# A change to a kernel

A Trainium2 kernel in raw Bass. Each change is traced through the code before it is run; then its result is given, and at the end why.

## The inputs

From the reference program:

~~~python
kernel_name = 'mk_decoder_preln_d1_seqx_r8_b0f0e4'
~~~

The reference program's inputs, by name, type and shape:

~~~text
x: float32 [64, 64, 128]
ctx_1024: float32 [64, 64, 128]
L0_attn_Wv: float32 [128, 128]
L0_attn_bv: float32 [128]
L0_attn_Wo: float32 [128, 128]
L0_attn_bo: float32 [128]
L0_ffn_router_w: float32 [7, 128]
L0_ffn_routing_bias: float32 [7]
L0_ffn_sw1: float32 [352, 128]
L0_ffn_sw2: float32 [128, 352]
L0_ffn_sw3: float32 [352, 128]
L0_ffn_ew1: float32 [7, 352, 128]
L0_ffn_ew2: float32 [7, 128, 352]
L0_ffn_ew3: float32 [7, 352, 128]
~~~

## The kernel

This version passes the check below. Parts that the changes do not touch are left out, as marked.

~~~python
from contextlib import ExitStack
import concourse.bass as bass
from concourse import mybir
P = 128
D = 128
S = 64
B = 64
H = 16
DK = D // H
NB = P // S
U = B // NB
G = 2
HG = H // G
HP = H // 2
E = 7
NE = E + 1
I = 352
NTOK = B * S
CH = 3
LAST = I - (CH - 1) * P
SLOTS = (NTOK + E * (P - 1)) // P
ROW = 2 * D + 2
WT, TOK = 2 * D, 2 * D + 1
VW = 2 * NB * (DK + 1)
VALL = 384
NOWHERE = 1.0e6
EPS = 1e-5
KNEE = 8.0
Q_KNEE = 1.0 + 2.718281828459045 ** -KNEE
F32 = mybir.dt.float32
I32 = mybir.dt.int32
ALU = mybir.AluOpType
ACT = mybir.ActivationFunctionType
AX = mybir.AxisListType
def build(nc, x, ctxk, ctxv, wv, bv, wo, bo, rw, rb, wup, wdn, ident, hmask, tri, small, tokens, out):
    ctx = ExitStack()
    with ctx:
        def sb(name, shape, dt=F32):
            return ctx.enter_context(nc.sbuf_tensor(name, shape, dt))
        sems = {}
        def sem(name):
            if name not in sems:
                sems[name] = ctx.enter_context(nc.semaphore(name))
            return sems[name]
        early = sb("early", [P, 3 * U * D])
        x_all = early[:, 0:U * D].rearrange("p (u d) -> p u d", u=U)
# ... lines 47 to 49 left out
        h_all = sb("h_all", [P, U, D])
        hT_all = sb("hT_all", [P, U, D])
# ... lines 52 to 55 left out
        rw_sb = sb("rw_sb", [P, E])
        bv_sb = sb("bv_sb", [P, D])
        bo_sb = sb("bo_sb", [P, D])
        rb_sb = sb("rb_sb", [P, E])
        id_sb = sb("id_sb", [P, P])
# ... lines 61 to 73 left out
        xn = {k: sb(f"xn_{k}", [P, D]) for k in "psx"}
        xnT = sb("xnT", [P, D])
        pn = sb("pn", [P, D])
# ... lines 77 to 79 left out
        v_bd = {k: [sb(f"v_bd_{k}{i}", [P, VALL]) for i in range(2)] for k in "sx"}
# ... lines 81 to 84 left out
        on = {k: sb(f"on_{k}", [P, HP, 2, DK]) for k in "sx"}
        orow = sb("orow", [P, D])
        onT = sb("onT", [P, D])
        att = sb("att", [P, D])
        hT = sb("hT", [P, D])
        logits = sb("logits", [P, U, E])
        bank = [ctx.enter_context(nc.psum_tensor(f"bank{i}", [P, 512], F32)) for i in range(8)]
# ... lines 92 to 94 left out
        ps_qT, ps_oT, ps_wo = (bank[7][:, i * P:(i + 1) * P] for i in range(3))
        ps_hT = bank[4][:, 0:P]
        ps_r = bank[5][:, 0:E]
# ... lines 98 to 106 left out
        ps_up = [bank[2], bank[3]]
        ps_gT = [bank[4], bank[5]]
        ps_y = [bank[6][:, 0:D], bank[7][:, 0:D]]
        ps_fhT = [bank[6][:, D:2 * D], bank[7][:, D:2 * D]]
        rt = {n: sb(f"rt_{n}", [P, U, E]) for n in ("l", "cl", "q", "pr", "t", "ml", "key", "eq", "oh")}
        r1 = {n: sb(f"r1_{n}", [P, U]) for n in ("max", "win", "p", "tw", "rtw", "c1", "pos")}
        meta = sb("meta", [P, U, 2])
# ... lines 114 to 119 left out
        ps_tot = bank[1][:, 0:E * U]
        load = lambda eng, dst, src, name: eng.dma_start(dst, src).then_inc(sem(name), 16)
        def at(unit):
            return unit + 1
        def steps(eng, body, n, head, tail):
            for t in range(head):
                body(t, t % 2)
            with eng.Fori(0, (n - head - tail) // 2) as i:
                for k in range(2):
                    body(i * 2 + (head + k), (head + k) % 2)
            for t in range(n - tail, n):
                body(t, t % 2)
        DELAY = {"p": 0, "s": 1, "w": 2, "x": 3, "r": 4}
        A_STEPS, A_PEEL, A_LOOP_END = U + 4, 6, U
        def phase_a(eng, body):
            def one(t, par, fixed):
                u = {k: t - d for k, d in DELAY.items()}
                parity = {k: (par - d) % 2 for k, d in DELAY.items()}
                live = lambda k, off=0: not fixed or 0 <= u[k] + off < U
                body(u, parity, live)
            for t in range(A_PEEL):
                one(t, t % 2, True)
            with eng.Fori(0, (A_LOOP_END - A_PEEL) // 2) as i:
                for k in range(2):
                    one(i * 2 + (A_PEEL + k), k % 2, False)
            for t in range(A_LOOP_END, A_STEPS):
                one(t, t % 2, True)
        def wait_apart(eng, name, value):
            value = value if isinstance(value, int) else eng.snap(eng.to_reg(value))
            eng.wait_ge(sem("ready"), 1)
            eng.wait_ge(sem(name), value)
        def early_unit(u):
            return isinstance(u, int) and u < 2
        def first_unit(u):
            return isinstance(u, int) and u < 1
        block = ctx.enter_context(nc.Block())
        o_dram = nc.dram_tensor("attention_out", (U, NB, H, S, DK), F32, kind="Internal").ap()
        o_rows = o_dram.rearrange("u b h q d -> (u b h q d)").rearrange("(u p c) -> u p c", p=P, c=D)
        hs_dram = nc.dram_tensor("sorted_rows", (SLOTS * P, ROW), F32, kind="Internal").ap()
# ... lines 159 to 184 left out
            def body(u, par, live):
                if live("s"):
                    sp.wait_ge(sem("s_on"), at(u["s"]))
                    for b in range(NB):
                        load(sp, o_dram[u["s"], b, :, :, :].rearrange("h q d -> q h d"),
                             on["s"][S * b:S * (b + 1), :, :, :].rearrange("p a c d -> p (a c) d"), "s_out")
                    sp.wait_ge(sem("s_out"), 16 * NB * at(u["s"]))
                    if not first_unit(u["s"]):
                        sp.wait_ge(sem("s_oT"), at(u["s"]) - 1)
                    load(sp, orow[:], o_rows[u["s"], :, :], "w_rows")
# ... lines 195 to 203 left out
        N_SMALL = 16 * 11
        ones_in_v = lambda v, h2: v[S * h2:S * (h2 + 1), 0:HP * VW].rearrange(
            "p (a b c d) -> p a b c d", a=HP, b=NB, c=2)[:, :, :, h2, DK:DK + 1]
        def v_slots(v, h2):
            return v[S * h2:S * (h2 + 1), 0:HP * VW].rearrange(
                "p (a b c d) -> p a b c d", a=HP, b=NB, c=2)[:, :, :, h2, 0:DK]
        @block.gpsimd
        def _(pool):
# ... lines 212 to 221 left out
            for k in "sx":
                for i in range(2):
                    for h2 in range(2):
                        nc.gpsimd.memset(ones_in_v(v_bd[k][i], h2), 1.0).then_inc(sem("v_ones"), 1)
            pool.wait_ge(sem("v_ones"), 8)
            pool.wait_ge(sem("ready"), 1)
            pool.wait_ge(sem("l_small"), N_SMALL)
            pool.wait_ge(sem("l_ctx"), 32)
            def rstd(k, u):
                pool.wait_ge(sem(f"{k}_ve"), at(u))
                nc.gpsimd.tensor_tensor(rs[k][:], ve[k][:], mhalf[:], ALU.pow).then_inc(sem(f"{k}_rs"), 1)
            def by_head(k, par, src, u):
                if not early_unit(u):
                    pool.wait_ge(sem(f"{k}_sc"), at(u) * 2 - 4)
                nc.gpsimd.tensor_tensor(
                    k_hd[k][par][:], src.unsqueeze(2).broadcast_to([P, G, HG, S]),
                    hmask_sb[:, 0:HG].unsqueeze(1).unsqueeze(3).broadcast_to([P, G, HG, S]),
                    ALU.mult).then_inc(sem(f"{k}_khd"), 1)
            def body(u, par, live):
                if live("p"):
                    rstd("p", u["p"])
                if live("w"):
                    by_head("x", par["w"], ck_all[:, u["w"], :].rearrange("p (g k) -> p g k", g=G), u["w"])
                    if not early_unit(u["w"]):
                        wait_apart(pool, "x_pv", at(u["w"]) * 2 - 4)
                    nc.gpsimd.tensor_tensor(
                        v_bd["x"][par["w"]][:, 0:HP * VW].rearrange("p (a c d) -> p a c d", c=2, d=DK + 1)[:, :, :, 0:DK],
                        cv_all[:, u["w"], :].rearrange("p (a d) -> p a d", d=DK).unsqueeze(2).broadcast_to([P, HP * NB, 2, DK]),
                        hmask_sb[:, HG:HG + 2].unsqueeze(1).unsqueeze(3).broadcast_to([P, HP * NB, 2, DK]),
                        ALU.mult).then_inc(sem("x_v"), 1)
                if live("p"):
                    pool.wait_ge(sem("p_pT"), at(u["p"]))
                    by_head("s", par["p"], pT[:, :, :], u["p"])
                if live("w"):
                    rstd("s", u["w"])
                if live("x"):
                    rstd("x", u["x"])
            phase_a(pool, body)
            pool.wait_ge(sem("prefilled"), 16)
            def send(n, p):
                wait_apart(pool, "f_y", at(n))
                pool.indirect_dma_start(
                    out=hs_dram, out_offset=bass.IndirectOffsetOnAxis(ap=place[p][:, 0:1], axis=0),
                    in_=rowb[p][:, :], in_offset=None).then_inc(sem(f"b_sent{p}"), 16)
            steps(pool, send, U, 0, 0)
            def put(s, p):
                wait_apart(pool, "f_y", at(s + U))
                pool.indirect_dma_start(
                    out=out, out_offset=bass.IndirectOffsetOnAxis(ap=token[p][:, 0:1], axis=0),
                    in_=yrow[p][:, :], in_offset=None,
                    bounds_check=NTOK - 1, oob_is_err=False).then_inc(sem(f"c_put{p}"), 16)
# ... lines 273 to 276 left out
        def _(pe):
# ... lines 278 to 280 left out
            def scores(k, par, u, g):
                if g == 0:
                    pe.wait_ge(sem(f"{k}_khd"), at(u))
                    pe.wait_ge(sem(f"{k}_qbd"), at(u))
                if not first_unit(u):
                    pe.wait_ge(sem(f"{k}_prT{g}"), at(u) - 1)
                nc.tensor.matmul(ps_s[k][g][:, :], q_bd[k][par][:, g, :],
                                 k_hd[k][par][:, g, :, :].rearrange("p h k -> p (h k)"),
                                 start=True, stop=True).then_inc(sem(f"{k}_sc"), 1)
            def turn(k, u, g):
                pe.wait_ge(sem(f"{k}_exp{g}"), at(u))
                for i in range(4):
                    last = nc.tensor.transpose(ps_s[k][g][:, i * P:(i + 1) * P],
                                               pr[k][:, g, 2 * i:2 * i + 2, :].rearrange("p h k -> p (h k)"), id_sb[:])
                last.then_inc(sem(f"{k}_turn{g}"), 1)
            def weigh(k, par, u, g):
                pe.wait_ge(sem(f"{k}_prT{g}"), at(u))
                if g == 0:
                    pe.wait_ge(sem(f"{k}_v"), at(u))
                    if not first_unit(u):
                        pe.wait_ge(sem(f"{k}_on"), at(u) - 1)
                    if k == "s" and not (isinstance(u, int) and u < 3):
                        pe.wait_ge(sem("r_hTall"), at(u) - 3)
                    if k == "x" and not first_unit(u):
                        pe.wait_ge(sem("r_log"), at(u) - 1)
                for i in range(4):
                    at_col = (4 * g + i) * VW
                    last = nc.tensor.matmul(ps_o[k][:, at_col:at_col + P], prT[k][:, g, i, :],
                                            v_bd[k][par][:, at_col:at_col + P], start=True, stop=True)
                last.then_inc(sem(f"{k}_pv"), 1)
            def body(u, par, live):
                if live("s"):
                    scores("s", par["s"], u["s"], 0)
                    scores("s", par["s"], u["s"], 1)
                if live("x"):
                    pe.wait_ge(sem("s_xn"), at(u["x"]))
                    nc.tensor.transpose(ps_qT, xn["s"][:], id_sb[:]).then_inc(sem("s_qT"), 1)
                if live("p"):
                    pe.wait_ge(sem("p_xn"), at(u["p"]))
                    if not first_unit(u["p"]):
                        pe.wait_ge(sem("p_pT"), at(u["p"]) - 1)
                    nc.tensor.transpose(ps_xT, xn["p"][:], id_sb[:]).then_inc(sem("p_xT"), 1)
                if live("r"):
                    pe.wait_ge(sem("x_xn"), at(u["r"]))
                    pe.wait_ge(sem("s_on"), min(at(u["r"]) + 2, U) if isinstance(u["r"], int) else at(u["r"]) + 2)
                    nc.tensor.transpose(ps_hT, xn["x"][:], id_sb[:]).then_inc(sem("r_hT"), 1)
                if live("p"):
                    pe.wait_ge(sem("p_xnT"), at(u["p"]))
                    nc.tensor.matmul(ps_p, xnT[:], wv_sb[:], start=True, stop=True).then_inc(sem("p_p"), 1)
                if live("r"):
                    pe.wait_ge(sem("r_hTs"), at(u["r"]))
                    nc.tensor.matmul(ps_r, hT[:], rw_sb[:], start=True, stop=True).then_inc(sem("r_r"), 1)
                if live("w"):
                    pe.wait_ge(sem("w_rows"), at(u["w"]) * 16)
                    if not first_unit(u["w"]):
                        pe.wait_ge(sem("x_qbd"), at(u["w"]) - 1)
                    nc.tensor.transpose(ps_oT, orow[:], id_sb[:]).then_inc(sem("s_oT"), 1)
                if live("x"):
                    scores("x", par["x"], u["x"], 0)
                if live("w"):
                    pe.wait_ge(sem("s_onT"), at(u["w"]))
                    nc.tensor.matmul(ps_wo, onT[:], wo_sb[:], start=True, stop=True).then_inc(sem("s_wo"), 1)
                if live("x"):
                    scores("x", par["x"], u["x"], 1)
                if live("s"):
                    turn("s", u["s"], 0)
                if live("p"):
                    pe.wait_ge(sem("p_pn"), at(u["p"]))
                    nc.tensor.transpose(ps_pT, pn[:], id_sb[:]).then_inc(sem("p_T"), 1)
                if live("s"):
                    turn("s", u["s"], 1)
                    weigh("s", par["s"], u["s"], 0)
                    weigh("s", par["s"], u["s"], 1)
                if live("x"):
                    turn("x", u["x"], 0)
                    turn("x", u["x"], 1)
                if live("x"):
                    weigh("x", par["x"], u["x"], 0)
                    weigh("x", par["x"], u["x"], 1)
            phase_a(pe, body)
            pe.wait_ge(sem("chosen"), 1)
            by_et = rt["oh"][:].rearrange("p u e -> p e u")
            nc.tensor.matmul(ps_pre, tri_sb[:, 0, :], by_et, start=True, stop=True)
            nc.tensor.matmul(ps_tot, tri_sb[:, 1, :], by_et, start=True, stop=True).then_inc(sem("counted"), 1)
            pe.wait_ge(sem("placed"), 1)
            pe.wait_ge(sem("l_w"), 16 * (1 + CH))
            def up(n, p, expert):
                if not early_unit(n):
                    pe.wait_ge(sem("f_act"), at(n) - 2)
                    pe.wait_ge(sem("f_g"), at(n) - 2)
                pe.wait_ge(sem("f_hT"), at(n))
                nc.tensor.matmul(ps_gate[p][:, 0:I], fhT[p][:], wup_sb[:, expert, 0:I],
                                 start=True, stop=True).then_inc(sem("f_gate"), 1)
                nc.tensor.matmul(ps_up[p][:, 0:I], fhT[p][:], wup_sb[:, expert, I:2 * I],
                                 start=True, stop=True).then_inc(sem("f_up"), 1)
            def turn_g(n, p):
                pe.wait_ge(sem("f_g"), at(n))
                if not early_unit(n):
                    pe.wait_ge(sem("f_gT"), at(n) - 2)
                for c in range(CH):
                    w = P if c < CH - 1 else LAST
                    last = nc.tensor.transpose(ps_gT[p][0:w, c * P:(c + 1) * P], gate[p][:, c * P:c * P + w], id_sb[:])
                last.then_inc(sem("f_turn"), 1)
            def down(n, p, expert):
                pe.wait_ge(sem("f_gT"), at(n))
                if not early_unit(n):
                    pe.wait_ge(sem("f_y"), at(n) - 2)
                for c in range(CH):
                    w = P if c < CH - 1 else LAST
                    last = nc.tensor.matmul(ps_y[p], gT[p][0:w, c, :], wdn_sb[0:w, expert, c, :],
                                            start=(c == 0), stop=(c == CH - 1))
                last.then_inc(sem("f_down"), 1)
            def shared(n, p):
                if not (isinstance(n, int) and n + 1 >= U):
                    up(n + 1, 1 - p, E)
                if not first_unit(n):
                    down(n - 1, 1 - p, E)
                turn_g(n, p)
# ... lines 399 to 401 left out
            def expert_of(s):
                return pe.value_load(slot_expert[0:1, s:s + 1] if isinstance(s, int) else slot_expert[0:1, bass.ds(s, 1)],
                                     min_val=0, max_val=E - 1)
            def to_hT(s, p):
                pe.wait_ge(sem("c_fx"), at(s))
                pe.wait_ge(sem("f_y"), at(s + U) - (2 if early_unit(s) else 4))
                nc.tensor.transpose(ps_fhT[p], fx[p][:], id_sb[:]).then_inc(sem("c_hT"), 1)
            def routed(s, p):
                tail = isinstance(s, int)
                if not (tail and s + 2 >= SLOTS):
                    to_hT(s + 2, p)
                if not (tail and s + 1 >= SLOTS):
                    up(s + (U + 1), 1 - p, expert_of(s + 1))
                if not first_unit(s):
                    if not (tail and s + 1 >= SLOTS):
                        pe.wait_ge(sem("f_hT"), at(s + U) + 1)
                    down(s + (U - 1), 1 - p, expert_of(s - 1))
                turn_g(s + U, p)
            to_hT(0, 0)
            to_hT(1, 1)
            up(U, 0, expert_of(0))
            steps(pe, routed, SLOTS, 2, 2)
            down(U + SLOTS - 1, (SLOTS - 1) % 2, expert_of(SLOTS - 1))
        @block.scalar
        def _(act):
            act.wait_ge(sem("zeros"), 1)
            def block_diagonal(k, par, u, src, wait):
                act.wait_ge(sem(wait), at(u))
                if k == "s":
                    if not early_unit(u):
                        act.wait_ge(sem("s_sc"), at(u) * 2 - 4)
                elif not first_unit(u):
                    act.wait_ge(sem("x_sc"), at(u) * 2 - 2)
                for g in range(G):
                    for b in range(NB):
                        last = nc.scalar.copy(q_bd[k][par][S * b:S * (b + 1), g, S * b:S * (b + 1)],
                                              src[S * g:S * (g + 1), S * b:S * (b + 1)])
                last.then_inc(sem(f"{k}_qbd"), 1)
            def exp(k, u, g):
                act.wait_ge(sem(f"{k}_sub{g}"), at(u))
                nc.scalar.activation(pr[k][:, g, :, :], pr[k][:, g, :, :], ACT.Exp,
                                     scale=float(DK) ** -0.5).then_inc(sem(f"{k}_exp{g}"), 1)
            def turned(k, u, g):
                act.wait_ge(sem(f"{k}_turn{g}"), at(u))
                if not first_unit(u):
                    act.wait_ge(sem(f"{k}_pv"), 2 * at(u) - 3 + g)
                nc.scalar.copy(prT[k][:, g, :, :].rearrange("p i q -> p (i q)"), ps_s[k][g][:, :]).then_inc(sem(f"{k}_prT{g}"), 1)
            def body(u, par, live):
                if live("x"):
                    block_diagonal("x", par["x"], u["x"], ps_qT, "s_qT")
                if live("p"):
                    act.wait_ge(sem("p_xT"), at(u["p"]))
                    nc.scalar.copy(xnT[:], ps_xT).then_inc(sem("p_xnT"), 1)
                if live("r"):
                    act.wait_ge(sem("r_hT"), at(u["r"]))
                    nc.scalar.copy(hT[:], ps_hT).then_inc(sem("r_hTs"), 1)
                    nc.scalar.copy(hT_all[:, u["r"], :], ps_hT).then_inc(sem("r_hTall"), 1)
                if live("w"):
                    act.wait_ge(sem("s_oT"), at(u["w"]))
                    nc.scalar.copy(onT[:], ps_oT).then_inc(sem("s_onT"), 1)
                if live("s"):
                    exp("s", u["s"], 0)
                    exp("s", u["s"], 1)
                    turned("s", u["s"], 0)
                if live("p"):
                    block_diagonal("s", par["p"], u["p"], ps_pT, "p_T")
                    if not first_unit(u["p"]):
                        act.wait_ge(sem("s_khd"), at(u["p"]) - 1)
                    for g in range(G):
                        for b in range(NB):
                            last = nc.scalar.copy(pT[S * b:S * (b + 1), g, :], ps_pT[S * g:S * (g + 1), S * b:S * (b + 1)])
                    last.then_inc(sem("p_pT"), 1)
                    if not early_unit(u["p"]):
                        act.wait_ge(sem("s_pv"), at(u["p"]) * 2 - 4)
                    for b in range(NB):
                        for h2 in range(2):
                            src = pn[S * b:S * (b + 1), :].rearrange("p (a c d) -> p a c d", a=HP, c=2)[:, :, h2, :]
                            last = nc.scalar.copy(v_slots(v_bd["s"][par["p"]], h2)[:, :, b, :], src)
                    last.then_inc(sem("s_v"), 1)
                if live("s"):
                    turned("s", u["s"], 1)
                if live("x"):
                    exp("x", u["x"], 0)
                    exp("x", u["x"], 1)
                    turned("x", u["x"], 0)
                    turned("x", u["x"], 1)
            phase_a(act, body)
            act.wait_ge(sem("clipped"), 1)
            nc.scalar.activation(rt["q"][:], rt["cl"][:], ACT.Exp, scale=-1.0).then_inc(sem("exped"), 1)
            def silu(n, p):
                act.wait_ge(sem("f_gate"), at(n))
                if not early_unit(n):
                    act.wait_ge(sem("f_turn"), at(n) - 2)
                nc.scalar.activation(gate[p][:], ps_gate[p][:, 0:I], ACT.Silu).then_inc(sem("f_act"), 1)
            def gate_turned(n, p):
                act.wait_ge(sem("f_turn"), at(n))
                if not early_unit(n):
                    act.wait_ge(sem("f_down"), at(n) - 2)
                nc.scalar.copy(gT[p][:, 0:CH - 1, :].rearrange("p c q -> p (c q)"), ps_gT[p][:, 0:(CH - 1) * P])
                nc.scalar.copy(gT[p][0:LAST, CH - 1, :], ps_gT[p][0:LAST, (CH - 1) * P:CH * P]).then_inc(sem("f_gT"), 1)
            def shared(n, p):
                if not (isinstance(n, int) and n + 1 >= U):
                    copy_hT(n + 1, 1 - p)
                silu(n, p)
                gate_turned(n, p)
            def copy_hT(n, p):
                if not early_unit(n):
                    act.wait_ge(sem("f_up"), at(n) - 2)
                nc.scalar.copy(fhT[p][:], hT_all[:, n, :]).then_inc(sem("f_hT"), 1)
            act.wait_ge(sem("r_hTall"), U)
            copy_hT(0, 0)
            steps(act, shared, U, 3, 1)
            def routed_hT(s, p):
                act.wait_ge(sem("c_hT"), at(s))
                act.wait_ge(sem("f_up"), at(s + U) - 2)
                nc.scalar.copy(fhT[p][:], ps_fhT[p]).then_inc(sem("f_hT"), 1)
            def routed(s, p):
                silu(s + U, p)
                if not (isinstance(s, int) and s + 2 >= SLOTS):
                    routed_hT(s + 2, p)
                gate_turned(s + U, p)
            routed_hT(0, 0)
            routed_hT(1, 1)
            steps(act, routed, SLOTS, 2, 2)
        @block.vector
        def _(dve):
            done = [0]
            def link(ins):
                done[0] += 1
                ins.then_inc(sem("chain"), 1)
                dve.wait_ge(sem("chain"), done[0])
            def stats(k, src, u):
                nc.vector.bn_stats(st[k][:], src).then_inc(sem(f"{k}_st"), 1)
                wait_apart(dve, f"{k}_st", at(u))
                nc.vector.bn_aggr(mv[k][:], st[k][:]).then_inc(sem(f"{k}_mv"), 1)
                dve.wait_ge(sem(f"{k}_mv"), at(u))
                nc.vector.tensor_scalar(ve[k][:], mv[k][:, 1:2], EPS, None, ALU.add).then_inc(sem(f"{k}_ve"), 1)
            def normed(k, src, u):
                dve.wait_ge(sem(f"{k}_rs"), at(u))
                nc.vector.tensor_scalar(xn[k][:], src, mv[k][:, 0:1], rs[k][:, 0:1], ALU.subtract, ALU.mult).then_inc(sem(f"{k}_xn"), 1)
            def soften(k, u, g):
                dve.wait_ge(sem(f"{k}_sc"), 2 * at(u) - 1 + g)
                sc = ps_s[k][g][:, :].rearrange("p (h k) -> p h k", h=HG)
                nc.vector.tensor_reduce(mx[k][:, g, :], sc, AX.X, ALU.max).then_inc(sem(f"{k}_mx"), 1)
                dve.wait_ge(sem(f"{k}_mx"), 2 * at(u) - 1 + g)
                if not first_unit(u):
                    dve.wait_ge(sem(f"{k}_turn{g}"), at(u) - 1)
                nc.vector.tensor_tensor(pr[k][:, g, :, :], sc, mx[k][:, g, :].unsqueeze(2).broadcast_to([P, HG, S]),
                                        ALU.subtract).then_inc(sem(f"{k}_sub{g}"), 1)
            def normalise(k, u):
                dve.wait_ge(sem(f"{k}_pv"), 2 * at(u))
                o = [ps_o[k][S * b:S * (b + 1), 0:HP * VW].rearrange("p (a b c d) -> p a b c d", a=HP, b=NB, c=2)[:, :, b, :, :]
                     for b in range(NB)]
                for b in range(NB):
                    last = nc.vector.reciprocal(rden[k][S * b:S * (b + 1), :, :], o[b][:, :, :, DK])
                last.then_inc(sem(f"{k}_rden"), 1)
                dve.wait_ge(sem(f"{k}_rden"), at(u))
                if k == "s" and not first_unit(u):
                    dve.wait_ge(sem("s_out"), 16 * NB * (at(u) - 1))
                for b in range(NB):
                    rows = slice(S * b, S * (b + 1))
                    last = nc.vector.tensor_tensor(on[k][rows, :, :, :], o[b][:, :, :, 0:DK],
                                                   rden[k][rows, :, :].unsqueeze(3).broadcast_to([S, HP, 2, DK]), ALU.mult)
                last.then_inc(sem(f"{k}_on"), 1)
            def body(u, par, live):
                if live("p"):
                    xu = x_all[:, u["p"], :]
                    stats("p", xu, u["p"])
                if live("s"):
                    soften("s", u["s"], 0)
                if live("p"):
                    if not first_unit(u["p"]):
                        dve.wait_ge(sem("p_xT"), at(u["p"]) - 1)
                    normed("p", xu, u["p"])
                if live("s"):
                    soften("s", u["s"], 1)
                if live("p"):
                    dve.wait_ge(sem("p_p"), at(u["p"]))
                    if not first_unit(u["p"]):
                        dve.wait_ge(sem("p_T"), at(u["p"]) - 1)
                        dve.wait_ge(sem("s_v"), at(u["p"]) - 1)
                    nc.vector.tensor_tensor(pn[:], ps_p, bv_sb[:], ALU.add).then_inc(sem("p_pn"), 1)
                if live("x"):
                    soften("x", u["x"], 0)
                if live("w"):
                    xs = x_all[:, u["w"], :]
                    dve.wait_ge(sem("s_wo"), at(u["w"]))
                    nc.vector.tensor_tensor(att[:], ps_wo, bo_sb[:], ALU.add).then_inc(sem("s_att"), 1)
                    dve.wait_ge(sem("s_att"), at(u["w"]))
                    nc.vector.tensor_tensor(xs, xs, att[:], ALU.add).then_inc(sem("s_x"), 1)
                    wait_apart(dve, "s_x", at(u["w"]))
                    stats("s", xs, u["w"])
                if live("x"):
                    soften("x", u["x"], 1)
                if live("r"):
                    dve.wait_ge(sem("r_r"), at(u["r"]))
                    nc.vector.tensor_copy(logits[:, u["r"], :], ps_r).then_inc(sem("r_log"), 1)
                if live("s"):
                    normalise("s", u["s"])
                if live("x"):
                    normalise("x", u["x"])
                if live("w"):
                    normed("s", xs, u["w"])
                if live("x"):
                    xx = x_all[:, u["x"], :]
                    dve.wait_ge(sem("x_on"), at(u["x"]))
                    nc.vector.tensor_tensor(xx, xx, on["x"][:].rearrange("p a b d -> p (a b d)"), ALU.add).then_inc(sem("x_x"), 1)
                    wait_apart(dve, "x_x", at(u["x"]))
                    stats("x", xx, u["x"])
                    normed("x", xx, u["x"])
                    dve.wait_ge(sem("x_xn"), at(u["x"]))
                    nc.vector.tensor_copy(h_all[:, u["x"], :], xn["x"][:]).then_inc(sem("x_h"), 1)
            dve.wait_ge(sem("l_small"), N_SMALL)
            dve.wait_ge(sem("l_x0"), 16)
            dve.wait_ge(sem("l_x1"), 16)
# ... lines 617 to 620 left out
            link(nc.vector.tensor_tensor(rt["l"][:], logits[:], bcu(rb_sb[:, :]), ALU.add))
            nc.vector.tensor_scalar(rt["cl"][:], rt["l"][:], -50.0, 50.0, ALU.max, ALU.min).then_inc(sem("clipped"), 1)
            dve.wait_ge(sem("exped"), 1)
            link(nc.vector.tensor_scalar(rt["q"][:], rt["q"][:], 1.0, None, ALU.add))
# ... lines 625 to 665 left out
            def gated(n, p):
                dve.wait_ge(sem("f_act"), at(n))
                dve.wait_ge(sem("f_up"), at(n))
                nc.vector.tensor_tensor(gate[p][:], gate[p][:], ps_up[p][:, 0:I], ALU.mult).then_inc(sem("f_g"), 1)
            def shared_row(n, p, sent):
                if sent is not None:
                    dve.wait_ge(sem(f"b_sent{p}"), sent)
                nc.vector.tensor_copy(rowb[p][:, 0:D], h_all[:, n, :])
                nc.vector.tensor_copy(rowb[p][:, WT:ROW], meta[:, n, :])
                nc.vector.tensor_copy(place[p][:], r1["pos"][:, n:n + 1] if isinstance(n, int) else r1["pos"][:, bass.ds(n, 1)])
                dve.wait_ge(sem("f_down"), at(n))
                nc.vector.scalar_tensor_tensor(
                    rowb[p][:, D:2 * D], ps_y[p], r1["c1"][:, n:n + 1] if isinstance(n, int) else r1["c1"][:, bass.ds(n, 1)],
                    x_all[:, n, :], ALU.mult, ALU.add).then_inc(sem("f_y"), 1)
                dve.wait_ge(sem("f_y"), at(n))
            def b_step(n, p, sent):
                gated(n, p)
                if not first_unit(n):
                    shared_row(n - 1, 1 - p, sent)
            dve.wait_ge(sem("placed"), 1)
            PEEL = 4
            for n in range(PEEL):
                b_step(n, n % 2, 16 * ((n - 1) // 2) if n >= 3 else None)
            with dve.Fori(0, (U - PEEL) // 2) as i:
                for k in range(2):
                    b_step(i * 2 + (PEEL + k), k, i * 16 + 16 * ((PEEL + k - 1) // 2))
            shared_row(U - 1, (U - 1) % 2, 16 * ((U - 1) // 2))
            def routed_in(s, p, landed):
                dve.wait_ge(sem(f"c_row{p}"), landed)
                if not early_unit(s):
                    dve.wait_ge(sem("c_hT"), at(s) - 2)
                nc.vector.tensor_copy(fx[p][:], hs_all[:, s, 0:D]).then_inc(sem("c_fx"), 1)
            def routed_row(s, p, put):
                if put is not None:
                    dve.wait_ge(sem(f"c_put{p}"), put)
                nc.vector.tensor_copy(token[p][:], hs_all[:, s, TOK:ROW])
                dve.wait_ge(sem("f_down"), at(s + U))
                nc.vector.scalar_tensor_tensor(yrow[p][:], ps_y[p], hs_all[:, s, WT:WT + 1], hs_all[:, s, D:2 * D],
                                               ALU.mult, ALU.add).then_inc(sem("f_y"), 1)
                dve.wait_ge(sem("f_y"), at(s + U))
            def c_step(s, p, landed, put):
                gated(s + U, p)
                if landed is not None:
                    routed_in(s + 2, p, landed)
                if not first_unit(s):
                    routed_row(s - 1, 1 - p, put)
            routed_in(0, 0, 16)
            routed_in(1, 1, 16)
            for s in range(PEEL):
                c_step(s, s % 2, 16 * ((s + 2) // 2 + 1), 16 * ((s - 1) // 2) if s >= 3 else None)
            with dve.Fori(0, (SLOTS - 2 - PEEL) // 2) as i:
                for k in range(2):
                    c_step(i * 2 + (PEEL + k), k, i * 16 + 16 * ((PEEL + k + 2) // 2 + 1), i * 16 + 16 * ((PEEL + k - 1) // 2))
            for s in range(SLOTS - 2, SLOTS):
                c_step(s, s % 2, None, 16 * ((s - 1) // 2))
            routed_row(SLOTS - 1, (SLOTS - 1) % 2, 16 * ((SLOTS - 1) // 2))
def kernel(**inputs):
# ... lines 723 to 747 left out
    aps = [nc.dram_tensor(k, v.shape, mybir.dt.from_np(v.dtype), kind="ExternalInput").ap() for k, v in arrays.items()]
    out = nc.dram_tensor("out", (NTOK, D), F32, kind="ExternalOutput").ap()
# ... lines 750 to 753 left out
~~~

## The check

Each version is built for the chip and then run in the instruction-level simulator with its race detector on. The run must end, and the outputs must be finite and agree with the reference within bounds. A version can fail by a data race, a semaphore race, a deadlock, NaN or inf, wrong values, a read of memory that it has not written, or a refusal by the build. The simulator fills memory that was never written with NaN and refuses most reads of bytes that still belong to an earlier tile.

## Change 1, to the kernel above

~~~diff
--- before.py
+++ after.py
@@ -85,7 +85,6 @@
         on = {k: sb(f"on_{k}", [P, HP, 2, DK]) for k in "sx"}
         orow = sb("orow", [P, D])
         onT = sb("onT", [P, D])
-        att = sb("att", [P, D])
         hT = sb("hT", [P, D])
         logits = sb("logits", [P, U, E])
         bank = [ctx.enter_context(nc.psum_tensor(f"bank{i}", [P, 512], F32)) for i in range(8)]
@@ -107,7 +106,7 @@
         ps_up = [bank[2], bank[3]]
         ps_gT = [bank[4], bank[5]]
         ps_y = [bank[6][:, 0:D], bank[7][:, 0:D]]
-        ps_fhT = [bank[6][:, D:2 * D], bank[7][:, D:2 * D]]
+        ps_fhT = [bank[4][:, CH * P:], bank[5][:, CH * P:]]
         rt = {n: sb(f"rt_{n}", [P, U, E]) for n in ("l", "cl", "q", "pr", "t", "ml", "key", "eq", "oh")}
         r1 = {n: sb(f"r1_{n}", [P, U]) for n in ("max", "win", "p", "tw", "rtw", "c1", "pos")}
         meta = sb("meta", [P, U, 2])
@@ -129,8 +128,8 @@
                     body(i * 2 + (head + k), (head + k) % 2)
             for t in range(n - tail, n):
                 body(t, t % 2)
-        DELAY = {"p": 0, "s": 1, "w": 2, "x": 3, "r": 4}
-        A_STEPS, A_PEEL, A_LOOP_END = U + 4, 6, U
+        DELAY = {"n": 0, "p": 1, "s": 2, "w": 3, "x": 4, "r": 5}
+        A_STEPS, A_PEEL, A_LOOP_END = U + 5, 6, U
         def phase_a(eng, body):
             def one(t, par, fixed):
                 u = {k: t - d for k, d in DELAY.items()}
@@ -238,8 +237,8 @@
                     hmask_sb[:, 0:HG].unsqueeze(1).unsqueeze(3).broadcast_to([P, G, HG, S]),
                     ALU.mult).then_inc(sem(f"{k}_khd"), 1)
             def body(u, par, live):
-                if live("p"):
-                    rstd("p", u["p"])
+                if live("r"):
+                    rstd("x", u["r"])
                 if live("w"):
                     by_head("x", par["w"], ck_all[:, u["w"], :].rearrange("p (g k) -> p g k", g=G), u["w"])
                     if not early_unit(u["w"]):
@@ -249,13 +248,17 @@
                         cv_all[:, u["w"], :].rearrange("p (a d) -> p a d", d=DK).unsqueeze(2).broadcast_to([P, HP * NB, 2, DK]),
                         hmask_sb[:, HG:HG + 2].unsqueeze(1).unsqueeze(3).broadcast_to([P, HP * NB, 2, DK]),
                         ALU.mult).then_inc(sem("x_v"), 1)
+                    rstd("s", u["w"])
                 if live("p"):
                     pool.wait_ge(sem("p_pT"), at(u["p"]))
                     by_head("s", par["p"], pT[:, :, :], u["p"])
-                if live("w"):
-                    rstd("s", u["w"])
-                if live("x"):
-                    rstd("x", u["x"])
+                    pool.wait_ge(sem("p_xn"), at(u["p"]))
+                    nc.gpsimd.tensor_tensor(x_all[:, u["p"], :], x_all[:, u["p"], :], bo_sb[:], ALU.add).then_inc(sem("p_xb"), 1)
+                if live("r"):
+                    wait_apart(pool, "x_xn", at(u["r"]))
+                    nc.gpsimd.tensor_copy(h_all[:, u["r"], :], xn["x"][:]).then_inc(sem("x_h"), 1)
+                if live("n"):
+                    rstd("p", u["n"])
             phase_a(pool, body)
             pool.wait_ge(sem("prefilled"), 16)
             def send(n, p):
@@ -309,9 +312,6 @@
                                             v_bd[k][par][:, at_col:at_col + P], start=True, stop=True)
                 last.then_inc(sem(f"{k}_pv"), 1)
             def body(u, par, live):
-                if live("s"):
-                    scores("s", par["s"], u["s"], 0)
-                    scores("s", par["s"], u["s"], 1)
                 if live("x"):
                     pe.wait_ge(sem("s_xn"), at(u["x"]))
                     nc.tensor.transpose(ps_qT, xn["s"][:], id_sb[:]).then_inc(sem("s_qT"), 1)
@@ -320,41 +320,44 @@
                     if not first_unit(u["p"]):
                         pe.wait_ge(sem("p_pT"), at(u["p"]) - 1)
                     nc.tensor.transpose(ps_xT, xn["p"][:], id_sb[:]).then_inc(sem("p_xT"), 1)
-                if live("r"):
-                    pe.wait_ge(sem("x_xn"), at(u["r"]))
-                    pe.wait_ge(sem("s_on"), min(at(u["r"]) + 2, U) if isinstance(u["r"], int) else at(u["r"]) + 2)
-                    nc.tensor.transpose(ps_hT, xn["x"][:], id_sb[:]).then_inc(sem("r_hT"), 1)
+                if live("s"):
+                    scores("s", par["s"], u["s"], 0)
                 if live("p"):
                     pe.wait_ge(sem("p_xnT"), at(u["p"]))
                     nc.tensor.matmul(ps_p, xnT[:], wv_sb[:], start=True, stop=True).then_inc(sem("p_p"), 1)
-                if live("r"):
-                    pe.wait_ge(sem("r_hTs"), at(u["r"]))
-                    nc.tensor.matmul(ps_r, hT[:], rw_sb[:], start=True, stop=True).then_inc(sem("r_r"), 1)
                 if live("w"):
                     pe.wait_ge(sem("w_rows"), at(u["w"]) * 16)
                     if not first_unit(u["w"]):
                         pe.wait_ge(sem("x_qbd"), at(u["w"]) - 1)
                     nc.tensor.transpose(ps_oT, orow[:], id_sb[:]).then_inc(sem("s_oT"), 1)
-                if live("x"):
-                    scores("x", par["x"], u["x"], 0)
+                if live("s"):
+                    scores("s", par["s"], u["s"], 1)
                 if live("w"):
                     pe.wait_ge(sem("s_onT"), at(u["w"]))
                     nc.tensor.matmul(ps_wo, onT[:], wo_sb[:], start=True, stop=True).then_inc(sem("s_wo"), 1)
                 if live("x"):
-                    scores("x", par["x"], u["x"], 1)
-                if live("s"):
-                    turn("s", u["s"], 0)
+                    scores("x", par["x"], u["x"], 0)
                 if live("p"):
                     pe.wait_ge(sem("p_pn"), at(u["p"]))
                     nc.tensor.transpose(ps_pT, pn[:], id_sb[:]).then_inc(sem("p_T"), 1)
-                if live("s"):
+                if live("x"):
+                    scores("x", par["x"], u["x"], 1)
+                if live("s"):
+                    turn("s", u["s"], 0)
                     turn("s", u["s"], 1)
+                if live("r"):
+                    pe.wait_ge(sem("x_xn"), at(u["r"]))
+                    pe.wait_ge(sem("s_on"), min(at(u["r"]) + 2, U) if isinstance(u["r"], int) else at(u["r"]) + 2)
+                    nc.tensor.transpose(ps_hT, xn["x"][:], id_sb[:]).then_inc(sem("r_hT"), 1)
+                if live("s"):
                     weigh("s", par["s"], u["s"], 0)
                     weigh("s", par["s"], u["s"], 1)
+                if live("r"):
+                    pe.wait_ge(sem("r_hTs"), at(u["r"]))
+                    nc.tensor.matmul(ps_r, hT[:], rw_sb[:], start=True, stop=True).then_inc(sem("r_r"), 1)
                 if live("x"):
                     turn("x", u["x"], 0)
                     turn("x", u["x"], 1)
-                if live("x"):
                     weigh("x", par["x"], u["x"], 0)
                     weigh("x", par["x"], u["x"], 1)
             phase_a(pe, body)
@@ -404,23 +407,25 @@
                                      min_val=0, max_val=E - 1)
             def to_hT(s, p):
                 pe.wait_ge(sem("c_fx"), at(s))
-                pe.wait_ge(sem("f_y"), at(s + U) - (2 if early_unit(s) else 4))
+                pe.wait_ge(sem("f_gT"), U if isinstance(s, int) and s < 3 else at(s + U) - 4)
+                if not early_unit(s):
+                    pe.wait_ge(sem("f_hT"), at(s + U) - 2)
                 nc.tensor.transpose(ps_fhT[p], fx[p][:], id_sb[:]).then_inc(sem("c_hT"), 1)
             def routed(s, p):
                 tail = isinstance(s, int)
-                if not (tail and s + 2 >= SLOTS):
-                    to_hT(s + 2, p)
                 if not (tail and s + 1 >= SLOTS):
                     up(s + (U + 1), 1 - p, expert_of(s + 1))
+                if not (tail and s + 3 >= SLOTS):
+                    to_hT(s + 3, 1 - p)
                 if not first_unit(s):
-                    if not (tail and s + 1 >= SLOTS):
-                        pe.wait_ge(sem("f_hT"), at(s + U) + 1)
                     down(s + (U - 1), 1 - p, expert_of(s - 1))
+                pe.wait_ge(sem("f_hT"), min(at(s + U) + 2, U + SLOTS) if tail else at(s + U) + 2)
                 turn_g(s + U, p)
             to_hT(0, 0)
             to_hT(1, 1)
             up(U, 0, expert_of(0))
-            steps(pe, routed, SLOTS, 2, 2)
+            to_hT(2, 0)
+            steps(pe, routed, SLOTS, 2, 4)
             down(U + SLOTS - 1, (SLOTS - 1) % 2, expert_of(SLOTS - 1))
         @block.scalar
         def _(act):
@@ -452,17 +457,22 @@
                 if live("p"):
                     act.wait_ge(sem("p_xT"), at(u["p"]))
                     nc.scalar.copy(xnT[:], ps_xT).then_inc(sem("p_xnT"), 1)
-                if live("r"):
-                    act.wait_ge(sem("r_hT"), at(u["r"]))
-                    nc.scalar.copy(hT[:], ps_hT).then_inc(sem("r_hTs"), 1)
-                    nc.scalar.copy(hT_all[:, u["r"], :], ps_hT).then_inc(sem("r_hTall"), 1)
                 if live("w"):
                     act.wait_ge(sem("s_oT"), at(u["w"]))
                     nc.scalar.copy(onT[:], ps_oT).then_inc(sem("s_onT"), 1)
                 if live("s"):
                     exp("s", u["s"], 0)
+                if live("p"):
+                    act.wait_ge(sem("p_pn"), at(u["p"]))
+                    if not early_unit(u["p"]):
+                        act.wait_ge(sem("s_pv"), at(u["p"]) * 2 - 4)
+                    for b in range(NB):
+                        for h2 in range(2):
+                            src = pn[S * b:S * (b + 1), :].rearrange("p (a c d) -> p a c d", a=HP, c=2)[:, :, h2, :]
+                            last = nc.scalar.copy(v_slots(v_bd["s"][par["p"]], h2)[:, :, b, :], src)
+                    last.then_inc(sem("s_v"), 1)
+                if live("s"):
                     exp("s", u["s"], 1)
-                    turned("s", u["s"], 0)
                 if live("p"):
                     block_diagonal("s", par["p"], u["p"], ps_pT, "p_T")
                     if not first_unit(u["p"]):
@@ -471,17 +481,16 @@
                         for b in range(NB):
                             last = nc.scalar.copy(pT[S * b:S * (b + 1), g, :], ps_pT[S * g:S * (g + 1), S * b:S * (b + 1)])
                     last.then_inc(sem("p_pT"), 1)
-                    if not early_unit(u["p"]):
-                        act.wait_ge(sem("s_pv"), at(u["p"]) * 2 - 4)
-                    for b in range(NB):
-                        for h2 in range(2):
-                            src = pn[S * b:S * (b + 1), :].rearrange("p (a c d) -> p a c d", a=HP, c=2)[:, :, h2, :]
-                            last = nc.scalar.copy(v_slots(v_bd["s"][par["p"]], h2)[:, :, b, :], src)
-                    last.then_inc(sem("s_v"), 1)
-                if live("s"):
+                if live("s"):
+                    turned("s", u["s"], 0)
                     turned("s", u["s"], 1)
                 if live("x"):
                     exp("x", u["x"], 0)
+                if live("r"):
+                    act.wait_ge(sem("r_hT"), at(u["r"]))
+                    nc.scalar.copy(hT[:], ps_hT).then_inc(sem("r_hTs"), 1)
+                    nc.scalar.copy(hT_all[:, u["r"], :], ps_hT).then_inc(sem("r_hTall"), 1)
+                if live("x"):
                     exp("x", u["x"], 1)
                     turned("x", u["x"], 0)
                     turned("x", u["x"], 1)
@@ -499,30 +508,37 @@
                     act.wait_ge(sem("f_down"), at(n) - 2)
                 nc.scalar.copy(gT[p][:, 0:CH - 1, :].rearrange("p c q -> p (c q)"), ps_gT[p][:, 0:(CH - 1) * P])
                 nc.scalar.copy(gT[p][0:LAST, CH - 1, :], ps_gT[p][0:LAST, (CH - 1) * P:CH * P]).then_inc(sem("f_gT"), 1)
-            def shared(n, p):
-                if not (isinstance(n, int) and n + 1 >= U):
-                    copy_hT(n + 1, 1 - p)
-                silu(n, p)
-                gate_turned(n, p)
             def copy_hT(n, p):
                 if not early_unit(n):
                     act.wait_ge(sem("f_up"), at(n) - 2)
                 nc.scalar.copy(fhT[p][:], hT_all[:, n, :]).then_inc(sem("f_hT"), 1)
+            def shared(n, p):
+                if not (isinstance(n, int) and n + 1 >= U):
+                    silu(n + 1, 1 - p)
+                if not (isinstance(n, int) and n + 3 >= U):
+                    copy_hT(n + 3, 1 - p)
+                gate_turned(n, p)
             act.wait_ge(sem("r_hTall"), U)
             copy_hT(0, 0)
-            steps(act, shared, U, 3, 1)
+            copy_hT(1, 1)
+            silu(0, 0)
+            copy_hT(2, 0)
+            steps(act, shared, U, 3, 3)
             def routed_hT(s, p):
                 act.wait_ge(sem("c_hT"), at(s))
                 act.wait_ge(sem("f_up"), at(s + U) - 2)
                 nc.scalar.copy(fhT[p][:], ps_fhT[p]).then_inc(sem("f_hT"), 1)
             def routed(s, p):
-                silu(s + U, p)
-                if not (isinstance(s, int) and s + 2 >= SLOTS):
-                    routed_hT(s + 2, p)
+                if not (isinstance(s, int) and s + 1 >= SLOTS):
+                    silu(s + (U + 1), 1 - p)
+                if not (isinstance(s, int) and s + 3 >= SLOTS):
+                    routed_hT(s + 3, 1 - p)
                 gate_turned(s + U, p)
             routed_hT(0, 0)
             routed_hT(1, 1)
-            steps(act, routed, SLOTS, 2, 2)
+            silu(U, 0)
+            routed_hT(2, 0)
+            steps(act, routed, SLOTS, 3, 3)
         @block.vector
         def _(dve):
             done = [0]
@@ -564,53 +580,55 @@
                                                    rden[k][rows, :, :].unsqueeze(3).broadcast_to([S, HP, 2, DK]), ALU.mult)
                 last.then_inc(sem(f"{k}_on"), 1)
             def body(u, par, live):
-                if live("p"):
-                    xu = x_all[:, u["p"], :]
-                    stats("p", xu, u["p"])
                 if live("s"):
                     soften("s", u["s"], 0)
-                if live("p"):
-                    if not first_unit(u["p"]):
-                        dve.wait_ge(sem("p_xT"), at(u["p"]) - 1)
-                    normed("p", xu, u["p"])
-                if live("s"):
-                    soften("s", u["s"], 1)
                 if live("p"):
                     dve.wait_ge(sem("p_p"), at(u["p"]))
                     if not first_unit(u["p"]):
                         dve.wait_ge(sem("p_T"), at(u["p"]) - 1)
                         dve.wait_ge(sem("s_v"), at(u["p"]) - 1)
                     nc.vector.tensor_tensor(pn[:], ps_p, bv_sb[:], ALU.add).then_inc(sem("p_pn"), 1)
+                if live("r"):
+                    if not first_unit(u["r"]):
+                        dve.wait_ge(sem("r_hT"), at(u["r"]) - 1)
+                        dve.wait_ge(sem("x_h"), at(u["r"]) - 1)
+                    normed("x", x_all[:, u["r"], :], u["r"])
+                if live("w"):
+                    xs = x_all[:, u["w"], :]
+                    dve.wait_ge(sem("p_xb"), at(u["w"]))
+                    dve.wait_ge(sem("s_wo"), at(u["w"]))
+                    nc.vector.tensor_tensor(xs, ps_wo, xs, ALU.add).then_inc(sem("s_x"), 1)
+                if live("s"):
+                    soften("s", u["s"], 1)
+                if live("w"):
+                    wait_apart(dve, "s_x", at(u["w"]))
+                    stats("s", xs, u["w"])
                 if live("x"):
                     soften("x", u["x"], 0)
                 if live("w"):
-                    xs = x_all[:, u["w"], :]
-                    dve.wait_ge(sem("s_wo"), at(u["w"]))
-                    nc.vector.tensor_tensor(att[:], ps_wo, bo_sb[:], ALU.add).then_inc(sem("s_att"), 1)
-                    dve.wait_ge(sem("s_att"), at(u["w"]))
-                    nc.vector.tensor_tensor(xs, xs, att[:], ALU.add).then_inc(sem("s_x"), 1)
-                    wait_apart(dve, "s_x", at(u["w"]))
-                    stats("s", xs, u["w"])
+                    if not first_unit(u["w"]):
+                        dve.wait_ge(sem("s_qT"), at(u["w"]) - 1)
+                    normed("s", xs, u["w"])
                 if live("x"):
                     soften("x", u["x"], 1)
+                if live("n"):
+                    stats("p", x_all[:, u["n"], :], u["n"])
+                if live("s"):
+                    normalise("s", u["s"])
                 if live("r"):
                     dve.wait_ge(sem("r_r"), at(u["r"]))
                     nc.vector.tensor_copy(logits[:, u["r"], :], ps_r).then_inc(sem("r_log"), 1)
-                if live("s"):
-                    normalise("s", u["s"])
+                if live("n"):
+                    if not first_unit(u["n"]):
+                        dve.wait_ge(sem("p_xT"), at(u["n"]) - 1)
+                    normed("p", x_all[:, u["n"], :], u["n"])
                 if live("x"):
                     normalise("x", u["x"])
-                if live("w"):
-                    normed("s", xs, u["w"])
-                if live("x"):
                     xx = x_all[:, u["x"], :]
                     dve.wait_ge(sem("x_on"), at(u["x"]))
                     nc.vector.tensor_tensor(xx, xx, on["x"][:].rearrange("p a b d -> p (a b d)"), ALU.add).then_inc(sem("x_x"), 1)
                     wait_apart(dve, "x_x", at(u["x"]))
                     stats("x", xx, u["x"])
-                    normed("x", xx, u["x"])
-                    dve.wait_ge(sem("x_xn"), at(u["x"]))
-                    nc.vector.tensor_copy(h_all[:, u["x"], :], xn["x"][:]).then_inc(sem("x_h"), 1)
             dve.wait_ge(sem("l_small"), N_SMALL)
             dve.wait_ge(sem("l_x0"), 16)
             dve.wait_ge(sem("l_x1"), 16)
@@ -679,16 +697,20 @@
                     x_all[:, n, :], ALU.mult, ALU.add).then_inc(sem("f_y"), 1)
                 dve.wait_ge(sem("f_y"), at(n))
             def b_step(n, p, sent):
-                gated(n, p)
+                if not (isinstance(n, int) and n + 1 >= U):
+                    gated(n + 1, 1 - p)
                 if not first_unit(n):
                     shared_row(n - 1, 1 - p, sent)
             dve.wait_ge(sem("placed"), 1)
+            gated(0, 0)
             PEEL = 4
             for n in range(PEEL):
                 b_step(n, n % 2, 16 * ((n - 1) // 2) if n >= 3 else None)
-            with dve.Fori(0, (U - PEEL) // 2) as i:
+            with dve.Fori(0, (U - PEEL - 2) // 2) as i:
                 for k in range(2):
                     b_step(i * 2 + (PEEL + k), k, i * 16 + 16 * ((PEEL + k - 1) // 2))
+            for n in range(U - 2, U):
+                b_step(n, n % 2, 16 * ((n - 1) // 2))
             shared_row(U - 1, (U - 1) % 2, 16 * ((U - 1) // 2))
             def routed_in(s, p, landed):
                 dve.wait_ge(sem(f"c_row{p}"), landed)
@@ -704,19 +726,22 @@
                                                ALU.mult, ALU.add).then_inc(sem("f_y"), 1)
                 dve.wait_ge(sem("f_y"), at(s + U))
             def c_step(s, p, landed, put):
-                gated(s + U, p)
+                if not (isinstance(s, int) and s + 1 >= SLOTS):
+                    gated(s + (U + 1), 1 - p)
                 if landed is not None:
-                    routed_in(s + 2, p, landed)
+                    routed_in(s + 4, p, landed)
                 if not first_unit(s):
                     routed_row(s - 1, 1 - p, put)
-            routed_in(0, 0, 16)
-            routed_in(1, 1, 16)
+            for s in range(3):
+                routed_in(s, s % 2, 16 * (s // 2 + 1))
+            gated(U, 0)
+            routed_in(3, 1, 32)
             for s in range(PEEL):
-                c_step(s, s % 2, 16 * ((s + 2) // 2 + 1), 16 * ((s - 1) // 2) if s >= 3 else None)
-            with dve.Fori(0, (SLOTS - 2 - PEEL) // 2) as i:
+                c_step(s, s % 2, 16 * ((s + 4) // 2 + 1), 16 * ((s - 1) // 2) if s >= 3 else None)
+            with dve.Fori(0, (SLOTS - 4 - PEEL) // 2) as i:
                 for k in range(2):
-                    c_step(i * 2 + (PEEL + k), k, i * 16 + 16 * ((PEEL + k + 2) // 2 + 1), i * 16 + 16 * ((PEEL + k - 1) // 2))
-            for s in range(SLOTS - 2, SLOTS):
+                    c_step(i * 2 + (PEEL + k), k, i * 16 + 16 * ((PEEL + k + 4) // 2 + 1), i * 16 + 16 * ((PEEL + k - 1) // 2))
+            for s in range(SLOTS - 4, SLOTS):
                 c_step(s, s % 2, None, 16 * ((s - 1) // 2))
             routed_row(SLOTS - 1, (SLOTS - 1) % 2, 16 * ((SLOTS - 1) // 2))
 def kernel(**inputs):
~~~

### Trace

1. The diff in order.
 - `att` goes. `ps_fhT` moves from banks 6/7 to columns 384:512 of banks 4/5.
 - `DELAY` gains "n" and every later stage shifts by one; `A_STEPS` = 37.
 - Pool: `rstd("x")` moves to stage r; new `p_xb` add on `x_all`; the `h_all` copy arrives; `rstd("p")` moves to n.
 - PE phase A is reordered. `to_hT` gets new waits; `routed` looks three slots ahead.
 - ACT: the `v_bd` copy comes earlier and the hT copies later; `silu` runs one unit ahead, the fhT copies three.
 - DVE: reordered; `att` folded away; `normed("x")` moves to r; `gated` runs one ahead, `routed_in` four.

2. Loop ranges. U = 32, SLOTS = 4985//128 = 38. Phase A peels t=0..5, loops t=6..31, and its tail is 32..36. At t=6, n..r = 6,5,4,3,2,1; at t=31 they are 31,30,29,28,27,26, so all are live. At t=36, r=31. `A_PEEL` is even, so parity holds. PE `steps(…,38,2,4)` loops 32 trips, s=2..33. ACT loops s=3..34, and s+3 reaches 37. DVE loops s=4..33, and s+4 reaches 37. ACT shared loops n=3..28, and n+3 reaches 31. DVE b loops n=4..29. Counts are even and in range.

3. Phase A order within step t; does it hang? PE starts with `s_xn` of unit t-4 (DVE, step t-1), then `p_xn` of t-1 (DVE, t-1), then scores s0, which need `s_khd` and `s_qbd` from step t-1. `p_p` needs ACT's `xnT`, whose predecessor on ACT needs only `s_qT`. The oT transpose needs `x_qbd` for t-4, made by ACT this step. `s_wo` follows scores s1, while DVE takes s_wo before soften s1, so neither blocks the other. `p_T` needs `p_pn`, placed early on DVE.

4. Can `weigh("s")` block on `r_hTall`? It asks at(t-2)-3 = t-4, the hT transpose issued just before. ACT reaches that copy after turned s0/s1 (turns already issued) and `exp("x",…,0)`, which needs soften x0, fed by scores x0, earlier on PE. DVE reaches soften x0 with no `s_pv` wait. `normalise("s")` comes later. `weigh("x")` asks `r_log` ≥ t-4: DVE's logits copy follows normalise s, and `r_r` precedes turn x. No cycle.

5. Pool in step t: `x_ve` for t-5 comes from DVE step t-1; `s_ve` for t-3 precedes DVE's `normed("s")`; `p_pT` comes from ACT after `p_T`; `x_xn` comes from DVE's early `normed("x")`; then `p_ve`, and only after it does DVE need `p_rs`. That chain runs forward.

6. Bank 4 holds `ps_hT`. Its sharing with `ps_o["s"]` is left out (partly left out: kernel), but the waits show it. At step t the last weigh s before the transpose was unit t-3; the wait is at(t-5)+2 = t-2, which covers it. First case: t=5, r=0, s_on ≥ 3, units 0..2. In the tail, does hT(30) at t=35 overwrite `ps_hT` while ACT still copies unit 29 into `hT_all`? PE waited only `r_hTs` directly. But `x_xn`(30) needs `x_pv`(30), which needs `turned("x")` at step 34, later on strict-FIFO ACT than the `hT_all` copy. t=36 closes the same way through x=31.

7. Bank 5 and bank 7. `ps_r` for t-5 is written after PE waited `x_xn` for t-5, which follows `x_on` of that unit. Bank 7: `ps_qT` is written after `s_xn`, whose unit has already passed `s_x`, the read of `ps_wo`. The oT write waits `x_qbd` ≥ at(w)-1; wo waits `s_onT`.

8. The new add. `x_all[:, u["p"], :]` is written by Pool after `p_xn`, so both stats and normed p have read it. `bo_sb` is covered by `l_small`. All operands are SBUF, legal for Pool. DVE waits `p_xb` before `tensor_tensor(xs, ps_wo, xs)`, with one PSUM input. The sum is still x + wo + bo. Different units are disjoint bytes.

9. Single buffers moved between stages.
 - `xn["s"]`: `s_qT` ≥ at(w)-1 added.
 - `xn["p"]`: `p_xT` ≥ at(n)-1 covers unit n-1.
 - `xn["x"]`: `r_hT` and `x_h` cover both readers.
 - `rs["p"]`: Pool has waited `p_xn` of n-1 beforehand.
 - `rs["s"]`: `s_ve` follows `s_wo`, which follows PE's `s_xn` wait.
 - `rs["x"]` and `mv["x"]`: stats x for t-4 follows the DVE wait on `r_r` of t-5, which followed `x_xn`. In the next step the stats of that unit are read, the right contents.
 - `ve["x"]`: `x_rs` waited by normed x first.
 - `pn`: `s_v` and `p_T` are still waited, and ACT now waits `p_pn` itself. `v_bd` with `s_pv` ≥ 2·at(p)-4 covers unit p-2.

10. `h_all` is now Pool's. DVE's last in-loop wait is `x_h` ≥ 31; does `shared_row(31)` read unit 31 ordered? The lines after `l_x1` are left out and may hold a covering wait (the U wait, say), which the old same-engine read also needed. In the printed lines `b_sent1` ≥ 240 comes only from sends issued on Pool after that copy, though issue on a queue is not itself a completion claim. This stays the thinnest place.

11. Phase B. PE up(n+1) needs f_act ≥ n, f_g ≥ n, f_hT ≥ n+2; ACT supplied copy n+1 in shared(n-2). `silu(n+1)` waits f_turn ≥ n, the last reader of that gate buffer. `copy_hT(n+3)` waits f_up ≥ n+2, that is up(n+1), same parity. `turn_g(n)` needs gated(n), done in b_step(n-1). Start: copies 0 and 1, silu 0, then copy 2 with f_up ≥ 1. Tail: shared_row(29) waits 224 = 14 sends; shared_row(30) 240 = 15. The main PE shared driver is left out.

12. Phase C banks 4/5. `to_hT(s+3,1-p)` waits f_gT ≥ U+s, so ACT has read gT of s-1 in that bank, and f_hT ≥ U+s+2, so hT of s+1 is read. s=0: U, unit 31 in bank 5; s=1: 33, unit U in bank 4. `turn_g(U+s,p)` waits f_hT ≥ U+s+3, so hT of s+2 in bank 4+p is read. At s=34 the value is 69, then 70, capped. No PE write meets an ACT read. The 128 columns end at 512.

13. Phase C hang? PE routed(s) needs c_fx ≥ s+4, from DVE c_step(s-1), after gated(U+s), whose up and silu belong to step s-1. ACT routed(s): silu needs up(U+s+1); hT(s+3) needs c_hT this step; gate_turned last. DVE `routed_in(s+4)` needs c_hT ≥ s+3, from PE routed(s-1). Start: routed_in(2) needs c_hT ≥ 1, and `to_hT(0)` needs only c_fx and f_gT ≥ U; up(U) comes before `to_hT(2)`, and `routed_hT(2)` waits f_up ≥ U+1. All move forward. `c_row` landed counts: s=4 gives 16·5, slots 0..8 even, five loads. The loads' own waits are left out.

14. Removed `f_y` waits in `to_hT` guarded banks 6/7, which it no longer touches; `down` keeps its own f_y ≥ at(n)-2. Each semaphore concerned still has one incrementing engine.

15. Weighing. No printed line gives a race, cycle or stale read. The riskiest new accesses are the shared use of banks 4/5, closed by the `f_gT`/`f_hT` waits, and the last `h_all` row, whose direct wait would lie in unprinted lines. The forecast is a pass.

Verdict before the run: it passes the check (chance of passing: 82 in 100).

### Result

The version failed with a data race.

~~~text
RaceCondition: Single-core race (core 0)
READ(h_all) without proper synchronization with prior op WRITE(h_all) which is Pool instruction #279, but this READ is only synchronized with Pool instructions through #278.
Prior Instruction I-469 :  PL TensorCopy wait:S[x_xn]>=32 out=[dt.float32@h_all_set+3968:[[4096, 128], [1, 128]]] in=[dt.float32@xn_x_set:[[128, 128], [1, 128]]]  update:S[x_h]++1
Current Instruction I-3450 : DVE TensorCopy wait:S[b_sent1]>=240 out=[dt.float32@rowb1_set:[[258, 128], [1, 128]]] in=[dt.float32@h_all_set+3968:[[4096, 128], [1, 128]]] 
~~~

## Trying a fix

Step 10 names the place: DVE I-3450 reads unit 31 of `h_all` with `b_sent1` ≥ 240, while Pool's copy I-469 makes `x_h` 32. DVE's last `x_h` wait is 31. The repair here waits for `x_h` ≥ U before phase B; waiting after `placed` covers every printed `shared_row` read at once.

~~~diff
--- before.py
+++ after.py
@@ -703,4 +703,5 @@
                     shared_row(n - 1, 1 - p, sent)
             dve.wait_ge(sem("placed"), 1)
+            dve.wait_ge(sem("x_h"), U)
             gated(0, 0)
             PEEL = 4
~~~

The added wait orders all 32 Pool copies before any `rowb` copy on DVE. Pool can finish them without phase B: the last needs only `x_xn` 32, which DVE issues in phase A, so no cycle appears. No buffer or count changes. The remaining risk is a second fault later, in the reordered phase C or in its left-out loads, that this stop hid. A pass is likely. Chance of passing: 84 in 100.

The patched version passed the check.

The run confirms that the added wait closes the race and brings no deadlock or wrong value; the patched version was not run on a chip. It cures the fault and keeps the whole change. It also holds `gated(0, 0)` and the first rows back for the last copy, although the waits in `body` already cover units 0 to 30. The same line just before `shared_row(U - 1, (U - 1) % 2, 16 * ((U - 1) // 2))` would hold back only the row that needs it.

## Why change 1 failed

An instruction's completion gates whatever waits on its own semaphore and does not hold back the next Pool instruction. The rule comes from the Trainium skill's GPSIMD page. So the sends that Pool issued after the copy do not stand for the copy's completion.

In the passing kernel DVE wrote `h_all` itself, so no Pool write stood behind this read.

The gap in time is long, so stale data on a chip looks unlikely, but no printed wait excludes it.

The trace in hindsight. The forecast of a pass was wrong. Step 10 reached the right row and semaphore, then left the place open with "which the old same-engine read also needed". That leaned on the chance that left-out lines of the old code already waited for `x_h` ≥ U. Nothing printed supports it: old writer and old reader were both DVE, and a need on one engine is no evidence of a wait that covers a new writer on another.

Two signs were at hand. The diff adds an `x_h` wait on DVE only inside `body`, one unit behind. And the step's own remark that issue on a queue is not completion ruled out `b_sent1` as a substitute.

Step 15 then said that no printed line gives a race. Step 9's `x_h` entry is right for reuse of `xn["x"]`, but says nothing about the reader of `h_all`.

Step 2 miscounts one thing: `steps(…,38,2,4)` makes 16 `Fori` trips of two bodies each, so 32 is the number of bodies, not of trips. Step 3 says that what precedes the `xnT` copy on ACT needs only `s_qT`; `block_diagonal` for x also waits `x_sc` ≥ `at(u) * 2 - 2`, which the scores of the step before supply, so no cycle arises. The ranges of the loops and the recounts of 240 and of the bank 4/5 waits hold.

To carry over. When a producer moves from the consumer's own engine to another, find for every read of the consumer, the last one included, a wait that orders it after the completion of the write that it reads: waits written as `at(u) - 1` for buffer reuse stop one short, and, where the new engine is Pool, completions of DMAs that it issued later, with neither a wait for that write nor an explicit drain on Pool in between, do not stand in for that wait.
